# A change to a kernel

A Trainium2 kernel in raw Bass. Each change is traced through the code before it is run; then its result is given, and at the end why.

## The inputs

From the reference program:

~~~python
kernel_name = 'mk_adj_resnorm_d2_adj_768_4b7732'
~~~

The reference program's inputs, by name, type and shape:

~~~text
x: float32 [128, 64, 768]
adj: bool [128, 64, 64]
L0_gnn_W: float32 [12, 768, 64]
L0_gnn_b: float32 [64]
L0_gnn_w_src: float32 [12, 64, 1]
L0_gnn_w_dst: float32 [12, 64, 1]
L0_gnn_H_w: float32 [768, 768]
L0_gnn_H_b: float32 [768]
L1_gnn_Wq: float32 [768, 768]
L1_gnn_bq: float32 [768]
L1_gnn_Wk: float32 [768, 768]
L1_gnn_bk: float32 [768]
L1_gnn_Wv: float32 [768, 768]
L1_gnn_bv: float32 [768]
L1_gnn_Wf: float32 [768, 768]
L1_gnn_bf: float32 [768]
~~~

## The kernel

This version passes the check below. Parts that the changes do not touch are left out, as marked.

~~~python
from contextlib import ExitStack
import concourse.bass as bass
from concourse import mybir
F32 = mybir.dt.float32
F32R = mybir.dt.float32r
U8 = mybir.dt.uint8
I32 = mybir.dt.int32
ALU = mybir.AluOpType
ACT = mybir.ActivationFunctionType
AX_X = mybir.AxisListType.X
P = 128
NODES = 64
D = 768
KC = D // P
HALF = D // 2
HEADS0, E0 = 12, 64
HEADS1, E1 = 6, 128
SCALE1 = float(1.0 / (E1 ** 0.5))
LEAKY = 0.2
MASKED0 = -999.0
MASKED1 = -9000000000000000.0
EPS = 1e-5
RSQRT_SEED = float(0x5F3759DF)
GT = 2
GN = GT * P
def banks(ps):
    return ps[:, :, 0:HALF]
def per_head(sb, heads):
    return sb.rearrange("p (a m) -> p a m", a=heads)
def over(col, heads, n):
    return col.unsqueeze(2).to_broadcast([col.shape[0], heads, n])
def rsqrt_seed(dve, var, v, y, seed, eps, done):
    done(dve.tensor_scalar(v, var, eps, None, ALU.add))
    done(dve.tensor_single_scalar(seed, v.bitcast(I32), 1, ALU.arith_shift_right))
    done(dve.tensor_scalar(y.bitcast(I32), seed, -1.0, RSQRT_SEED, ALU.mult, ALU.add))
def rsqrt_round(dve, v, y, q, r, done):
    done(dve.tensor_tensor(q, y, y, ALU.mult))
    done(dve.tensor_tensor(q, q, v, ALU.mult))
    done(dve.tensor_scalar(r, q, 0.375, -1.25, ALU.mult, ALU.add))
    done(dve.tensor_tensor(r, r, q, ALU.mult))
    done(dve.scalar_tensor_tensor(out=y, in0=r, scalar=1.875, in1=y, op0=ALU.add, op1=ALU.mult))
RSQRT_STEPS = 13
def product(pe, out, left, right):
    terms = [(c, a, b) for c in range(KC) for a, b in ((0, 0), (0, 1), (1, 0))]
    for n, (c, a, b) in enumerate(terms):
        ins = pe.matmul(out, left[a][c], right[b][c], start=(n == 0), stop=(n == len(terms) - 1))
    return ins
def identity(pool, ident, ones, sem_ones, sem_ident):
    pool.wait_ge(sem_ones, 1)
    pool.affine_select(out=ident, in_=ones, compare_op=ALU.is_equal, fill=0.0, base=0,
                       pattern=[[-1, P]], channel_multiplier=1).then_inc(sem_ident, 1)
def two_graph_layers(nc, x, adj, W0, b0, w_src, w_dst, H_t, H_b, Wq, bq, Wk, bk, Wv, bv, Wf, bf, out):
    NT = x.shape[0] // P
    NG = x.shape[0] // GN
    HB = HEADS0 // 2
    EW = E0 + 1
    BLK = 512
    PAIRS = HEADS1 // 2
    PN = 2 * GT
    EARLY = 6
    PREFETCH = 14
    feat_rows = nc.dram_tensor("feat_scratch", list(x.shape), F32).ap()
    gate_rows = nc.dram_tensor("gate_scratch", list(x.shape), F32).ap()
    dst_rows = nc.dram_tensor("dst_scratch", [2, P * HEADS0], F32).ap()
    def tiles(a):
        return a.rearrange("(t p) d -> t p d", p=P)
    def groups(a):
        return a.rearrange("(g t p) d -> g p t d", t=GT, p=P)
    x_t, adj_t, feat_t, gate_t = tiles(x), tiles(adj), tiles(feat_rows), tiles(gate_rows)
    x_g, adj_g, out_g = groups(x), groups(adj), groups(out)
    with ExitStack() as ctx:
        def sem(name):
            return ctx.enter_context(nc.semaphore(name))
        base = -(-nc.sbuf_base // 32) * 32
        def at(offset, name, shape, dt=F32):
            return nc.alloc_sbuf_tensor_at(name, shape, dt, offset=base + offset)
        MAT = KC * D * 4
        wq_hi, wq_lo, wk_hi, wk_lo = (at(n * MAT, name, [P, KC, D], F32R)
                                      for n, name in enumerate(("wq_hi", "wq_lo", "wk_hi", "wk_lo")))
        w0_hi = at(4 * MAT, "w0_hi", [P, KC, 2 * D], F32R)
        w0_lo = at(6 * MAT, "w0_lo", [P, KC, 2 * D], F32R)
        wv_hi, wv_lo, wf_hi, wf_lo = (at((4 + n) * MAT, name, [P, KC, D], F32R)
                                      for n, name in enumerate(("wv_hi", "wv_lo", "wf_hi", "wf_lo")))
        w0_raw = at(6 * MAT, "w0_raw", [P, KC, 2 * D])
        wq_raw, wk_raw, wv_raw, wf_raw = (at(n * MAT, name, [P, KC, D])
                                          for n, name in ((1, "wq_raw"), (3, "wk_raw"), (5, "wv_raw"), (7, "wf_raw")))
        feat_first = at(0, "feat_first", [P, GT, D])
        gate_first = at(GT * D * 4, "gate_first", [P, GT, D])
        BOTH = 8 * MAT
        ident = at(BOTH, "ident", [P, P])
        stats = at(BOTH + 512, "stats", [P, GT, 2, 6])
        mean_var = at(BOTH + 608, "mean_var", [P, GT, 2])
        var, rstd, sq, tmp = (at(BOTH + 640 + 32 * n, name, [P, GT]) for n, name in enumerate(("var", "rstd", "sq", "tmp")))
        seed = at(BOTH + 768, "seed", [P, GT], I32)
        x_even = at(BOTH + 800, "x_even", [P, GT, D])
        S = BOTH + 800 + GT * D * 4
        xT = at(S, "xT", [P, 2, 2, KC, P], F32R)
        wsrc_all = at(S + 12288, "wsrc_all", [P, D])
        wdst_all = at(S + 15360, "wdst_all", [P, D])
        x_tok = at(S + 18432, "x_tok", [P, D])
        th = at(S + 21504, "th", [P, D])
        th_src = at(S + 24576, "th_src", [P, D])
        ones = at(S + 24576, "ones", [P, P])
        Hb_less1 = at(S + 27648, "Hb_less1", [P, D])
        dst_all = at(S + 30720, "dst_all", [P, D])
        th_dst = dst_all
        logits = at(S + 33792, "logits", [P, D])
        probs = logits
        h_one = at(S + 36864, "h_one", [P, 2, HEADS0, EW])
        probsT = at(S + 43104, "probsT", [P, HEADS0, NODES])
        att = at(S + 46176, "att", [P, D])
        feat = at(S + 49248, "feat", [P, D])
        gate = at(S + 52320, "gate", [P, D])
        adj_u8 = at(S + 55392, "adj_u8", [P, 4, NODES], U8)
        not_adj = at(S + 55648, "not_adj", [P, 2, NODES], U8)
# ... lines 116 to 140 left out
        x1_tok = [x_even, x_odd]
        with ExitStack() as banks0:
            ps_hg = banks0.enter_context(nc.psum_tensor("ps_hg", [P, 3 * BLK], F32))
            ps_t = banks0.enter_context(nc.psum_tensor("ps_t", [P, 2, BLK], F32))
            ps_pv = banks0.enter_context(nc.psum_tensor("ps_pv", [P, 2, BLK], F32))
        ps_k, ps_s, ps_pt, ps_c, ps_a0, ps_a1, ps_a2, ps_q = (
            ctx.enter_context(nc.psum_tensor(name, [P, BLK], F32))
            for name in ("ps_k", "ps_s", "ps_pt", "ps_c", "ps_a0", "ps_a1", "ps_a2", "ps_q"))
        ps_a = [ps_a0, ps_a1, ps_a2]
        ps_x = [ps_q, ps_k, ps_s]
        ps_ctx = [ps_c, ps_c, ps_pt]
        v_order = [0, 2, 1, 3]
        v_bank = [0, 1, 2, 0]
        o_bank = [1, 2, 0, 1]
        memsets, ident_ok, fixed, consts_in = (sem(n) for n in ("memsets", "ident_ok", "fixed", "consts_in"))
        w0_in = [sem(f"w0_in{n}") for n in range(2 * KC)]
        w0_rounded, w0_ready = sem("w0_rounded"), sem("w0_ready")
        x_in, xT_done, hi_done, lo_done = (sem(n) for n in ("x_in", "xT_done", "hi_done", "lo_done"))
        adj_in = [sem(f"adj_in{s}") for s in range(4)]
        h_done, g_done, pt_done, pv_done = (sem(n) for n in ("h_done", "g_done", "pt_done", "pv_done"))
        tanh_done, h_copied, mask_done, thdst_done, thsrc_done, dst_done, src_done = (
            sem(n) for n in ("tanh_done", "h_copied", "mask_done", "thdst_done", "thsrc_done", "dst_done", "src_done"))
        dst_stored, dst_in = sem("dst_stored"), sem("dst_in")
        sum_done, leaky_done, masked_done, max_done, shift_done, exp_done, ptc_done = (
            sem(n) for n in ("sum_done", "leaky_done", "masked_done", "max_done", "shift_done", "exp_done", "ptc_done"))
        inv_done, att_done, relu_done, eexp_done, elu_done = (
            sem(n) for n in ("inv_done", "att_done", "relu_done", "eexp_done", "elu_done"))
        z_done, gate_done, feat_stored, gate_stored = (
            sem(n) for n in ("z_done", "gate_done", "feat_stored", "gate_stored"))
        w1_in = [sem(f"w1_in{n}") for n in range(4 * KC)]
        w1_rounded, w1_ready = sem("w1_rounded"), sem("w1_ready")
        cols_in, bf_in, bd_zero = (sem(n) for n in ("cols_in", "bf_in", "bd_zero"))
        x1_in = [sem(f"x1_in{s}") for s in range(2)]
        adj1_in = [sem(f"adj1_in{s}") for s in range(2)]
        stored = [sem(f"stored{s}") for s in range(2)]
        fg_first = [sem(f"fg_first{t}") for t in range(GT)]
        fg_in, delta_done, gated_done, mixed = (sem(n) for n in ("fg_in", "delta_done", "gated_done", "mixed"))
        in_stat, in_mv, in_newton, x1_ready = (sem(n) for n in ("in_stat", "in_mv", "in_newton", "x1_ready"))
        x1T_done, x1hi_done, x1lo_done = (sem(n) for n in ("x1T_done", "x1hi_done", "x1lo_done"))
        v_done, v_copied, o_done, o_added = (sem(n) for n in ("v_done", "v_copied", "o_done", "o_added"))
        q_done, q_copied, k_done, k_copied, s_done = (
            sem(n) for n in ("q_done", "q_copied", "k_done", "k_copied", "s_done"))
        bias_mask, logit_done, max1_done, exp1_done, inv1_done, probs_done = (
            sem(n) for n in ("bias_mask", "logit_done", "max1_done", "exp1_done", "inv1_done", "probs_done"))
        pt1_done, ptc_act, ptc_dve, c_done, c_hi, c_lo = (
            sem(n) for n in ("pt1_done", "ptc_act", "ptc_dve", "c_done", "c_hi", "c_lo"))
        biased, stat_done, mv_done, newton, norm_done = (
            sem(n) for n in ("biased", "stat_done", "mv_done", "newton", "norm_done"))
        block = ctx.enter_context(nc.Block())
        def graph(g):
            return slice(g * NODES, (g + 1) * NODES)
        def copy_block(copy, buf, t, g, signal):
            s = graph(g)
            out_ = probs1T[s, buf, :, s].rearrange("p (h t) n -> p h t n", t=GT)[:, :, t, :]
            src_ = ps_pt[t * NODES:(t + 1) * NODES, 0:2 * P].rearrange("p (h n) -> p h n", h=2)[:, :, s]
            copy(out_, src_).then_inc(signal, 1)
        w0_chunks = [(src_, c, raw[:, c, cols], w0_hi[:, c, cols], w0_lo[:, c, cols])
                     for src_, raw, cols in ((W0, w0_raw, slice(0, D)), (H_t, w0_raw, slice(D, 2 * D))) for c in range(KC)]
        w1_chunks = [(src_, c, raw[:, c, :], hi[:, c, :], lo[:, c, :])
                     for src_, raw, hi, lo in ((Wq, wq_raw, wq_hi, wq_lo), (Wk, wk_raw, wk_hi, wk_lo),
                                               (Wv, wv_raw, wv_hi, wv_lo), (Wf, wf_raw, wf_hi, wf_lo))
                     for c in range(KC)]
        EARLY_W1 = 2 * KC
        def load_chunk(sp, chunk, signal):
            src_, c, raw, _, _ = chunk
            sp.dma_start(raw, src_[c * P:(c + 1) * P, :]).then_inc(signal, 16)
        def w0_round(act, n):
            _, _, raw, hi, _ = w0_chunks[n]
            act.wait_ge(w0_in[n], 16)
            act.copy(hi, raw).then_inc(w0_rounded, 1)
        def w0_rest(dve, n):
            _, _, raw, hi, lo = w0_chunks[n]
            dve.wait_ge(w0_rounded, n + 1)
            dve.tensor_tensor(lo, raw, hi.bitcast(F32), ALU.subtract).then_inc(w0_ready, 1)
        def w1_round(act, n):
            _, _, raw, hi, _ = w1_chunks[n]
            act.wait_ge(w1_in[n], 16)
            act.copy(hi, raw).then_inc(w1_rounded, 1)
        def w1_rest(dve, n):
            _, _, raw, hi, lo = w1_chunks[n]
            dve.wait_ge(w1_rounded, n + 1)
            dve.tensor_tensor(lo, raw, hi.bitcast(F32), ALU.subtract).then_inc(w1_ready, 1)
        @block.sync
        def _(sp):
            def load_x(T):
                sp.dma_start(x_tok[:, :], x_t[T]).then_inc(x_in, 16)
            def load_adj(T):
                sp.dma_start(adj_u8[:, T % 4, :], adj_t[T]).then_inc(adj_in[T % 4], 16)
            def store_gate(T):
                sp.wait_ge(gate_done, 2 * (T + 1))
                sp.dma_start(gate_t[T], gate[:, :]).then_inc(gate_stored, 16)
            def store_feat(T):
                sp.wait_ge(elu_done, T + 1)
                sp.dma_start(feat_t[T], feat[:, :]).then_inc(feat_stored, 16)
            def spread_dst(T):
                sp.wait_ge(dst_done, T + 1)
                if T >= 1:
                    sp.wait_ge(sum_done, T)
                sp.dma_start(dst_rows[T % 2].rearrange("(p a) -> p a", p=P), dst[:, :]).then_inc(dst_stored, 16)
                sp.wait_ge(dst_stored, 16 * (T + 1))
                for g in range(2):
                    sp.dma_start(dst_all[graph(g), :],
                                 dst_rows[T % 2][g * D:(g + 1) * D].partition_broadcast(NODES)).then_inc(dst_in, 16)
            load_x(0)
            for n in range(KC):
                load_chunk(sp, w0_chunks[n], w0_in[n])
            for T in range(2):
                load_adj(T)
            for n in range(KC, 2 * KC):
                load_chunk(sp, w0_chunks[n], w0_in[n])
            for out_, row in ((wdst_all, w_dst), (wsrc_all, w_src), (b_less1, b0), (Hb_less1, H_b)):
                sp.dma_start(out_[:, :], row.partition_broadcast(P)).then_inc(consts_in, 16)
            sp.wait_ge(xT_done, 1)
            load_x(1)
            for T in range(NT):
                if T >= 1:
                    store_gate(T - 1)
                if T + 2 < NT:
                    sp.wait_ge(xT_done, T + 2)
                    load_x(T + 2)
                    sp.wait_ge(mask_done, T + 1)
                    load_adj(T + 2)
                spread_dst(T)
                if T >= 2:
                    store_feat(T - 2)
                if T == EARLY - 1:
                    sp.dma_start(x1_tok[0][:, :, :], x_g[0]).then_inc(x1_in[0], 16)
                    for t in range(GT):
                        sp.wait_ge(feat_stored, 16 * (t + 1))
                        sp.wait_ge(gate_stored, 16 * (t + 1))
                        sp.dma_start(feat_first[:, t, :], feat_t[t]).then_inc(fg_first[t], 16)
                        sp.dma_start(gate_first[:, t, :], gate_t[t]).then_inc(fg_first[t], 16)
                if PREFETCH <= T < PREFETCH + EARLY_W1:
                    n = T - PREFETCH
                    if n == 0:
                        sp.wait_ge(gated_done, GT)
                        sp.wait_ge(mixed, GT)
                    load_chunk(sp, w1_chunks[n], w1_in[n])
            sp.wait_ge(xT_done, NT)
            sp.dma_start(adj1_u8[:, 0], adj_g[0]).then_inc(adj1_in[0], 16)
            sp.dma_start(adj1_u8[:, 1], adj_g[1]).then_inc(adj1_in[1], 16)
            for col, bias in ((bq_col, bq), (bk_col, bk), (bv_col, bv)):
                sp.dma_start(col[:, :], bias).then_inc(cols_in, 16)
            sp.wait_ge(g_done, NT)
            for n in range(EARLY_W1, 4 * KC):
                load_chunk(sp, w1_chunks[n], w1_in[n])
            store_gate(NT - 1)
            store_feat(NT - 2)
            def feat_and_gate(G, t):
                sp.wait_ge(feat_stored, 16 * (GT * G + t + 1))
                sp.wait_ge(gate_stored, 16 * (GT * G + t + 1))
                sp.dma_start(feat_in[:, :], feat_t[GT * G + t]).then_inc(fg_in, 16)
                sp.dma_start(gate_in[:, :], gate_t[GT * G + t]).then_inc(fg_in, 16)
            sp.wait_ge(src_done, NT)
            sp.wait_ge(z_done, NT)
            feat_and_gate(1, 0)
# ... lines 297 to 306 left out
                    sp.wait_ge(mixed, GT * (G + 2))
                    feat_and_gate(G + 2, 0)
                for t in range(GT):
                    sp.wait_ge(norm_done, GT * G + t + 1)
                    sp.dma_start(out_g[G][:, t, :], x1_tok[s][:, t, :]).then_inc(stored[s], 16)
                if G + 2 < NG:
                    sp.dma_start(adj1_u8[:, s], adj_g[G + 2]).then_inc(adj1_in[s], 16)
                    sp.wait_ge(stored[s], 16 * GT * (G // 2 + 1))
                    sp.dma_start(x1_tok[s][:, :, :], x_g[G + 2]).then_inc(x1_in[s], 16)
                    sp.wait_ge(mixed, GT * (G + 2) + 1)
                    feat_and_gate(G + 2, 1)
            for s in range(2):
                sp.wait_ge(stored[s], 16 * GT * (NG // 2))
        @block.gpsimd
        def _(pool):
            pool.memset(ones[:, :], 1.0).then_inc(memsets, 1)
            identity(pool, ident[:, :], ones[:, :], memsets, ident_ok)
            pool.wait_ge(consts_in, 64)
            pool.tensor_scalar(b_less1[:, :], b_less1[:, :], -1.0, None, ALU.add).then_inc(memsets, 1)
            def gated(G, t, feat_, gate_):
                pool.wait_ge(x1_in[G % 2], 16 * (G // 2 + 1))
                if G == 0:
                    pool.wait_ge(fg_first[t], 32)
                else:
                    pool.wait_ge(fg_in, 32 * (GT * (G - 1) + t + 1))
                pool.tensor_tensor(feat_, feat_, x1_tok[G % 2][:, t, :], ALU.subtract).then_inc(delta_done, 1)
                pool.wait_ge(delta_done, GT * G + t + 1)
                pool.tensor_tensor(feat_, feat_, gate_, ALU.mult).then_inc(gated_done, 1)
            for T in range(NT):
                pool.wait_ge(thdst_done, T + 1)
                pool.wait_ge(ident_ok, 1)
                if T >= 1:
                    pool.wait_ge(src_done, T)
                pool.tensor_tensor(th_src[:, :], th[:, :], wsrc_all[:, :], ALU.mult).then_inc(thsrc_done, 1)
                if EARLY <= T < EARLY + GT:
                    t = T - EARLY
                    gated(0, t, feat_first[:, t, :], gate_first[:, t, :])
            pool.wait_ge(src_done, NT)
            pool.wait_ge(xT_done, NT)
            pool.memset(probs1T[:, :, :, :], 0.0).then_inc(bd_zero, 1)
            for t in range(GT):
                gated(1, t, feat_in[:, :], gate_in[:, :])
            pool.wait_ge(bf_in, 16)
            for G in range(NG):
                s = G % 2
                pool.wait_ge(x1T_done, 3 * (G + 1))
                for t in range(GT):
                    pool.tensor_tensor(x1_tok[s][:, t, :], x1_tok[s][:, t, :], bf_all[:, :], ALU.add).then_inc(biased, 1)
                if 1 <= G < NG - 1:
                    for t in range(GT):
                        gated(G + 1, t, feat_in[:, :], gate_in[:, :])
        @block.scalar
        def _(act):
            def round_x(T):
                act.wait_ge(xT_done, T + 1)
                if T >= 2:
                    act.wait_ge(g_done, T - 1)
                act.copy(xT[:, T % 2, 0, :, :].rearrange("p (b c) n -> p b (c n)", b=2), banks(ps_t)).then_inc(hi_done, 1)
            def copy_probs(T):
                act.wait_ge(pt_done, T + 1)
                if T >= 1:
                    act.wait_ge(pv_done, T)
                for parity in range(2):
                    for g in range(2):
                        out_ = probsT[graph(g), :, :].rearrange("p (b c two) n -> p b c two n", b=2, two=2)
                        pair = banks(ps_t)[graph(parity), :, :].rearrange("p b (c n) -> p b c n", c=KC // 2)
                        ins = act.copy(out_[:, :, :, parity, :], pair[:, :, :, graph(g)])
                ins.then_inc(ptc_done, 1)
            def gate_of(T):
                act.wait_ge(z_done, T + 1)
                act.activation(gate[:, :], gate[:, :], ACT.Tanh, scale=0.5).then_inc(gate_done, 1)
                act.wait_ge(gate_done, 2 * T + 1)
                act.activation(gate[:, :], gate[:, :], ACT.Copy, scale=0.5, bias=0.5).then_inc(gate_done, 1)
            def mask_of(T):
                act.wait_ge(adj_in[T % 4], 16 * (T // 4 + 1))
                if T >= 2:
                    act.wait_ge(masked_done, T - 1)
                act.activation(not_adj[:, T % 2, :], adj_u8[:, T % 4, :], ACT.Copy, scale=-1.0, bias=1.0).then_inc(mask_done, 1)
            def tanh_h(T):
                act.wait_ge(h_done, T + 1)
                if T >= 1:
                    act.wait_ge(thdst_done, T)
                    act.wait_ge(thsrc_done, T)
                act.activation(th[:, :], ps_hg[:, 0:D], ACT.Tanh).then_inc(tanh_done, 1)
            def exp_scores(T):
                act.wait_ge(shift_done, T + 1)
                act.activation(probs[:, :], logits[:, :], ACT.Exp).then_inc(exp_done, 1)
            def elu_exp(T):
                act.wait_ge(att_done, T + 1)
                if T >= 1:
                    act.wait_ge(feat_stored, 16 * T)
                act.activation(feat[:, :], att[:, :], ACT.Relu, scale=-1.0, bias=-1.0).then_inc(relu_done, 1)
                act.wait_ge(relu_done, T + 1)
                act.activation(feat[:, :], feat[:, :], ACT.Exp, scale=-1.0).then_inc(eexp_done, 1)
            round_x(0)
            for n in range(2 * KC):
                w0_round(act, n)
            for T in range(NT):
                if T >= 2:
                    copy_probs(T - 2)
                if T >= 1:
                    gate_of(T - 1)
                mask_of(T)
                if T + 1 < NT:
                    round_x(T + 1)
                tanh_h(T)
                if T >= 1:
                    exp_scores(T - 1)
                if T >= 2:
                    elu_exp(T - 2)
                if PREFETCH < T <= PREFETCH + EARLY_W1:
                    w1_round(act, T - PREFETCH - 1)
            def round_x1(G):
                for n in range(3):
                    act.wait_ge(x1T_done, 3 * G + n + 1)
                    act.copy(x1T_hi[:, 2 * n:2 * n + 2, :],
                             ps_x[n][:, :].rearrange("p (c n) -> p c n", c=2)).then_inc(x1hi_done, 1)
            def heads_out(dst_, ps, col, j, signal):
                for h in range(2):
                    a = 2 * j + h
                    act.activation(dst_[h], ps[:, h * GN:(h + 1) * GN], ACT.Identity,
                                   bias=col[:, a:a + 1]).then_inc(signal, 1)
            def bias_of_mask(G):
                act.wait_ge(adj1_in[G % 2], 16 * (G // 2 + 1))
                if G >= 1:
                    act.wait_ge(logit_done, PAIRS * G)
                act.activation(mask[:, :, :], adj1_u8[:, G % 2], ACT.Copy, scale=-MASKED1, bias=MASKED1).then_inc(bias_mask, 1)
            def q_out(G, j):
                act.wait_ge(q_done, PAIRS * G + j + 1)
                heads_out([qT[:, j % 2, h, :] for h in range(2)], ps_q, bq_col, j, q_copied)
            def k_out(G, j):
                act.wait_ge(k_done, PAIRS * G + j + 1)
                heads_out([kT[:, h, :] for h in range(2)], ps_k, bk_col, j, k_copied)
            def exps(G, j):
                act.wait_ge(max1_done, PAIRS * G + j + 1)
                for k in range(PN):
                    act.activation(scores_sb[:, k, :], scores_sb[:, k, :], ACT.Exp, bias=neg_max1[:, k:k + 1],
                                   accum_out=row_sum1[:, k:k + 1]).then_inc(exp1_done, 1)
            def value_out(G, k):
                n = v_order[k]
                act.wait_ge(v_done, 2 * GT * G + k + 1)
                act.copy(v_tok[:, n // 2, (n % 2) * HALF:(n % 2 + 1) * HALF],
                         ps_a[v_bank[k]][:, 0:HALF]).then_inc(v_copied, 1)
            def probs_out(G, j):
                act.wait_ge(pt1_done, PAIRS * G + j + 1)
                for g in range(2):
                    copy_block(act.copy, (G + j) % 2, 0, g, ptc_act)
            def context_hi(G, j):
                act.wait_ge(c_done, PAIRS * G + j + 1)
                heads_out([cT_hi[:, 2 * j + h, :] for h in range(2)], ps_ctx[j], bv_col, j, c_hi)
# ... lines 457 to 465 left out
            for n in range(3):
                w1_round(act, EARLY_W1 + n)
            k_out(0, 0)
            elu_exp(NT - 2)
            copy_probs(NT - 1)
            for n in range(3, KC):
                w1_round(act, EARLY_W1 + n)
            for G in range(NG):
                if G >= 1:
# ... lines 475 to 486 left out
                if G == 0:
                    for n in range(KC, KC + 3):
                        w1_round(act, EARLY_W1 + n)
                k_out(G, 2)
                if G == 0:
# ... lines 492 to 496 left out
                value_out(G, 2)
                if G == 0:
                    for n in range(KC + 3, 2 * KC):
                        w1_round(act, EARLY_W1 + n)
                    act.wait_ge(feat_stored, 16 * NT)
                    act.wait_ge(gate_stored, 16 * NT)
                context_hi(G, 0)
                probs_out(G, 2)
                value_out(G, 3)
                context_hi(G, 1)
                context_hi(G, 2)
                if G + 1 < NG:
                    round_x1(G + 1)
        @block.vector
        def _(dve):
            def rest_x(T):
                dve.wait_ge(hi_done, T + 1)
                dve.tensor_tensor(xT[:, T % 2, 1, :, :].rearrange("p (b c) n -> p b (c n)", b=2), banks(ps_t),
                                  xT[:, T % 2, 0, :, :].bitcast(F32).rearrange("p (b c) n -> p b (c n)", b=2),
                                  ALU.subtract).then_inc(lo_done, 1)
            def softmax_scores(T):
                dve.wait_ge(dst_in, 32 * (T + 1))
                dve.wait_ge(src_done, T + 1)
                if T >= 1:
                    dve.wait_ge(pt_done, T)
                dve.tensor_tensor(per_head(logits[:, :], HEADS0), dst_all[:, :].rearrange("p (m a) -> p a m", a=HEADS0),
                                  over(src[:, T % 2, :], HEADS0, NODES), ALU.add).then_inc(sum_done, 1)
                dve.wait_ge(sum_done, T + 1)
                dve.scalar_tensor_tensor(out=logits[:, :], in0=logits[:, :], scalar=LEAKY, in1=logits[:, :],
                                         op0=ALU.mult, op1=ALU.max).then_inc(leaky_done, 1)
                dve.wait_ge(leaky_done, T + 1)
                dve.wait_ge(mask_done, T + 1)
                dve.copy_predicated(
                    per_head(logits[:, :], HEADS0),
                    not_adj[:, T % 2, :].unsqueeze(1).to_broadcast([P, HEADS0, NODES]),
                    masked[:, 0:1].unsqueeze(2).to_broadcast([P, HEADS0, NODES])).then_inc(masked_done, 1)
                dve.wait_ge(masked_done, T + 1)
                dve.tensor_reduce(neg_max[:, :], per_head(logits[:, :], HEADS0), AX_X, ALU.max,
                                  negate=True).then_inc(max_done, 1)
                dve.wait_ge(max_done, T + 1)
                dve.tensor_tensor(per_head(logits[:, :], HEADS0), per_head(logits[:, :], HEADS0),
                                  over(neg_max[:, :], HEADS0, NODES), ALU.add).then_inc(shift_done, 1)
            def dst_scores(T):
                dve.wait_ge(tanh_done, T + 1)
                dve.tensor_tensor(th_dst[:, :], th[:, :], wdst_all[:, :], ALU.mult).then_inc(thdst_done, 1)
                dve.wait_ge(thdst_done, T + 1)
                if T >= 1:
                    dve.wait_ge(dst_stored, 16 * T)
                dve.tensor_reduce(dst[:, :], per_head(th_dst[:, :], HEADS0), AX_X, ALU.add).then_inc(dst_done, 1)
            def attention(T):
                pv = ps_pv[:, :, 0:HB * EW].rearrange("p b (a e) -> p b a e", e=EW)
                dve.wait_ge(pv_done, T + 1)
                dve.reciprocal(row_inv[:, :, :], pv[:, :, :, E0]).then_inc(inv_done, 1)
                dve.wait_ge(inv_done, T + 1)
                dve.tensor_tensor(att[:, :].rearrange("p (b a e) -> p b a e", b=2, e=E0), pv[:, :, :, 0:E0],
                                  row_inv[:, :, :].unsqueeze(3).to_broadcast([P, 2, HB, E0]),
                                  ALU.mult).then_inc(att_done, 1)
            def bias_h(T):
                dve.wait_ge(h_done, T + 1)
                dve.wait_ge(tanh_done, T + 1)
                if T >= 2:
                    dve.wait_ge(pv_done, T - 1)
                dve.tensor_tensor(h_one[:, T % 2, :, 0:E0], per_head(ps_hg[:, 0:D], HEADS0),
                                  b_less1[:, :].unsqueeze(1).to_broadcast([P, HEADS0, E0]),
                                  ALU.add).then_inc(h_copied, 1)
            def src_scores(T):
                dve.wait_ge(thsrc_done, T + 1)
                dve.tensor_reduce(src[:, T % 2, :], per_head(th_src[:, :], HEADS0), AX_X, ALU.add).then_inc(src_done, 1)
            def bias_g(T):
                dve.wait_ge(g_done, T + 1)
                if T >= 1:
                    dve.wait_ge(gate_stored, 16 * T)
                dve.tensor_tensor(gate[:, :], ps_hg[:, D:2 * D], Hb_less1[:, :], ALU.add).then_inc(z_done, 1)
            def elu(T):
                dve.wait_ge(eexp_done, T + 1)
                dve.scalar_tensor_tensor(out=feat[:, :], in0=att[:, :], scalar=-1.0, in1=feat[:, :],
                                         op0=ALU.max, op1=ALU.add).then_inc(elu_done, 1)
            def counted(signal, start):
                n = [start]
                def done(ins):
                    n[0] += 1
                    ins.then_inc(signal, 1)
                    dve.wait_ge(signal, n[0])
                return done
            def rstd_start(signal, count):
                done = counted(signal, count * RSQRT_STEPS)
                rsqrt_seed(dve, mean_var[:, :, 1], var[:, :], rstd[:, :], seed[:, :], EPS, done)
                rsqrt_round(dve, var[:, :], rstd[:, :], sq[:, :], tmp[:, :], done)
            def rstd_end(signal, count):
                rsqrt_round(dve, var[:, :], rstd[:, :], sq[:, :], tmp[:, :], counted(signal, count * RSQRT_STEPS + 8))
            def mix(G, t, feat_):
                x_ = x1_tok[G % 2][:, t, :]
                dve.wait_ge(gated_done, GT * G + t + 1)
                dve.scalar_tensor_tensor(out=x_, in0=x_, scalar=2.0, in1=feat_, op0=ALU.mult,
                                         op1=ALU.add).then_inc(mixed, 1)
                dve.wait_ge(mixed, GT * G + t + 1)
                for n in range(2):
                    ins = dve.bn_stats(stats[:, t, n, :], x1_tok[G % 2][:, t, n * HALF:(n + 1) * HALF])
                ins.then_inc(in_stat, 1)
            def input_moments(G):
                dve.wait_ge(in_stat, GT * (G + 1))
                for t in range(GT):
                    dve.bn_aggr(mean_var[:, t, :], stats[:, t]).then_inc(in_mv, 1)
                dve.wait_ge(in_mv, GT * (G + 1))
            def input_norm(G):
                for t in range(GT):
                    dve.tensor_scalar(x1_tok[G % 2][:, t, :], x1_tok[G % 2][:, t, :], mean_var[:, t, 0:1],
                                      rstd[:, t:t + 1], ALU.subtract, ALU.mult).then_inc(x1_ready, 1)
# ... lines 605 to 612 left out
            for T in range(NT):
# ... lines 614 to 617 left out
                dst_scores(T)
                if T >= 2:
                    attention(T - 2)
                bias_h(T)
                src_scores(T)
                bias_g(T)
                if T >= 2:
                    elu(T - 2)
                if EARLY + 1 <= T < EARLY + 1 + GT:
                    t = T - EARLY - 1
                    mix(0, t, feat_first[:, t, :])
                elif T == EARLY + 1 + GT:
                    input_moments(0)
                    rstd_start(in_newton, 0)
                elif T == EARLY + 2 + GT:
                    rstd_end(in_newton, 0)
                    input_norm(0)
                if PREFETCH < T <= PREFETCH + EARLY_W1:
                    w1_rest(dve, T - PREFETCH - 1)
            def rest_x1(G):
                for n in range(3):
                    dve.wait_ge(x1hi_done, 3 * G + n + 1)
                    dve.tensor_tensor(x1T_lo[:, 2 * n:2 * n + 2, :],
                                      ps_x[n][:, :].rearrange("p (c n) -> p c n", c=2),
                                      x1T_hi[:, 2 * n:2 * n + 2, :].bitcast(F32), ALU.subtract).then_inc(x1lo_done, 1)
            def logits_of(G, j):
                dve.wait_ge(s_done, PAIRS * G + j + 1)
                if j == 0:
                    dve.wait_ge(bias_mask, G + 1)
                else:
                    dve.wait_ge(pt1_done, PAIRS * G + j)
                dve.scalar_tensor_tensor(
                    out=scores_sb.rearrange("p (h t) m -> p h t m", t=GT),
                    in0=ps_s[:, 0:2 * P].rearrange("p (h t m) -> p h t m", h=2, t=GT),
                    scalar=SCALE1, in1=mask[:, :, :].unsqueeze(1).to_broadcast([P, 2, GT, NODES]),
                    op0=ALU.mult, op1=ALU.add).then_inc(logit_done, 1)
                dve.wait_ge(logit_done, PAIRS * G + j + 1)
                dve.tensor_reduce(neg_max1[:, :], scores_sb[:, :, :], AX_X, ALU.max, negate=True).then_inc(max1_done, 1)
            def normalise(G, j):
                dve.wait_ge(exp1_done, PN * (PAIRS * G + j + 1))
                dve.reciprocal(row_inv1[:, :], row_sum1[:, :]).then_inc(inv1_done, 1)
                dve.wait_ge(inv1_done, PAIRS * G + j + 1)
                dve.tensor_tensor(scores_sb[:, :, :], scores_sb[:, :, :], over(row_inv1[:, :], PN, NODES),
                                  ALU.mult).then_inc(probs_done, 1)
            def probs_out(G, j):
                dve.wait_ge(pt1_done, PAIRS * G + j + 1)
                for g in range(2):
                    copy_block(dve.tensor_copy, (G + j) % 2, 1, g, ptc_dve)
            def context_lo(G, j):
                dve.wait_ge(c_hi, 2 * (PAIRS * G + j + 1))
                for h in range(2):
                    a = 2 * j + h
                    dve.scalar_tensor_tensor(out=cT_lo[:, a, :], in0=ps_ctx[j][:, h * GN:(h + 1) * GN],
                                             scalar=bv_col[:, a:a + 1], in1=cT_hi[:, a, :].bitcast(F32),
                                             op0=ALU.add, op1=ALU.subtract).then_inc(c_lo, 1)
# ... lines 673 to 675 left out
            for n in range(3):
                w1_rest(dve, EARLY_W1 + n)
            elu(NT - 2)
            for n in range(3, KC):
                w1_rest(dve, EARLY_W1 + n)
            attention(NT - 1)
            for G in range(NG):
# ... lines 683 to 693 left out
                if G == 0:
                    mix(1, 0, feat_in[:, :])
                    for n in range(KC, KC + 3):
                        w1_rest(dve, EARLY_W1 + n)
                elif G + 1 < NG:
                    mix(G + 1, 1, feat_in[:, :])
# ... lines 700 to 714 left out
                if G == 0:
                    for n in range(KC + 3, 2 * KC):
                        w1_rest(dve, EARLY_W1 + n)
                context_lo(G, 1)
                context_lo(G, 2)
# ... lines 720 to 722 left out
                for n in range(2 * GT):
                    t, cols = n // 2, slice((n % 2) * HALF, (n % 2 + 1) * HALF)
                    x_ = x1_tok[G % 2][:, t, cols]
                    dve.wait_ge(o_done, 2 * GT * G + n + 1)
                    dve.tensor_tensor(x_, ps_a[o_bank[n]][:, 0:HALF], x_, ALU.add).then_inc(o_added, 1)
                    dve.wait_ge(o_added, 2 * GT * G + n + 1)
                    ins = dve.bn_stats(stats[:, t, n % 2, :], x_)
                ins.then_inc(stat_done, 1)
                dve.wait_ge(stat_done, G + 1)
                for t in range(GT):
                    dve.bn_aggr(mean_var[:, t, :], stats[:, t]).then_inc(mv_done, 1)
                dve.wait_ge(mv_done, GT * (G + 1))
                rstd_start(newton, G)
                rstd_end(newton, G)
                for t in range(GT):
                    dve.tensor_scalar(x1_tok[G % 2][:, t, :], x1_tok[G % 2][:, t, :], mean_var[:, t, 0:1],
                                      rstd[:, t:t + 1], ALU.subtract, ALU.mult).then_inc(norm_done, 1)
        @block.tensor
        def _(pe):
            def transpose_x(T):
                pe.wait_ge(x_in, 16 * (T + 1))
                if T >= 3:
                    pe.wait_ge(ptc_done, T - 2)
                for c in range(KC):
                    ins = pe.transpose(banks(ps_t)[:, c // 3, (c % 3) * P:(c % 3 + 1) * P],
                                       x_tok[:, c * P:(c + 1) * P], ident[:, :])
                ins.then_inc(xT_done, 1)
            def project(k, T):
                cols = slice(k * BLK, (k + 1) * BLK)
                left = [[xT[:, T % 2, part, c, :] for c in range(KC)] for part in range(2)]
                right = [[t[:, c, cols] for c in range(KC)] for t in (w0_hi, w0_lo)]
                for c in range(KC):
                    if T == 0:
                        pe.wait_ge(w0_ready, (0 if k == 0 else KC) + c + 1)
                    for n, (a, b) in enumerate(((0, 0), (0, 1), (1, 0))):
                        ins = pe.matmul(ps_hg[:, cols], left[a][c], right[b][c], start=(c == 0 and n == 0),
                                        stop=(c == KC - 1 and n == 2))
                return ins
            def transpose_probs(T):
                pe.wait_ge(exp_done, T + 1)
                if T + 2 < NT:
                    pe.wait_ge(lo_done, T + 3)
                if T >= 1:
                    pe.wait_ge(ptc_done, T)
                for c in range(KC):
                    ins = pe.transpose(banks(ps_t)[:, c // 3, (c % 3) * P:(c % 3 + 1) * P],
                                       probs[:, c * P:(c + 1) * P], ident[:, :])
                ins.then_inc(pt_done, 1)
            def values(T):
                pe.wait_ge(ident_ok, 1)
                pe.wait_ge(ptc_done, T + 1)
                if T >= 1:
                    pe.wait_ge(att_done, T)
                for a in range(HEADS0):
                    col = (a % HB) * EW
                    for g in range(2):
                        ins = pe.matmul(ps_pv[graph(g), a // HB, col:col + EW], probsT[graph(g), a, :],
                                        h_one[graph(g), T % 2, a, :], start=True, stop=True)
                ins.then_inc(pv_done, 1)
            pe.wait_ge(ident_ok, 1)
            transpose_x(0)
            for T in range(NT):
                pe.wait_ge(lo_done, T + 1)
                if T >= 1:
                    pe.wait_ge(h_copied, T)
                project(0, T)
                if T + 1 < NT:
                    transpose_x(T + 1)
                if T >= 1:
                    pe.wait_ge(z_done, T)
                project(1, T).then_inc(h_done, 1)
                if T >= 2:
                    values(T - 2)
                project(2, T).then_inc(g_done, 1)
                if T >= 1:
                    transpose_probs(T - 1)
            def transpose_x1(G):
                pe.wait_ge(x1_ready, GT * (G + 1))
                if G == 0:
                    pe.wait_ge(h_copied, NT)
                for n in range(3):
                    if G == 0 and n == 2:
                        pe.wait_ge(z_done, NT)
                    for c in range(2):
                        for t in range(GT):
                            ins = pe.transpose(ps_x[n][:, c * GN + t * P:c * GN + (t + 1) * P],
                                               x1_tok[G % 2][:, t, (2 * n + c) * P:(2 * n + c + 1) * P], ident[:, :])
                    ins.then_inc(x1T_done, 1)
            def nodes(T, t):
                return [[a[:, c, t * P:(t + 1) * P] for c in range(KC)] for a in T]
            def weights(hi, lo, cols):
                return [[w[:, c, cols] for c in range(KC)] for w in (hi, lo)]
            x1T, cT = (x1T_hi, x1T_lo), (cT_hi, cT_lo)
            all_nodes = [[a[:, c, :] for c in range(KC)] for a in x1T]
            def heads(hi, lo, ps, j, signal):
                for h in range(2):
                    a = 2 * j + h
                    ins = product(pe, ps[:, h * GN:(h + 1) * GN], weights(hi, lo, slice(a * E1, (a + 1) * E1)), all_nodes)
                ins.then_inc(signal, 1)
            def query(G, j):
                if j > 0:
                    pe.wait_ge(q_copied, 2 * (PAIRS * G + j))
                heads(wq_hi, wq_lo, ps_q, j, q_done)
            def key(G, j):
                if j > 0:
                    pe.wait_ge(k_copied, 2 * (PAIRS * G + j))
                heads(wk_hi, wk_lo, ps_k, j, k_done)
            def scores(G, j):
                pe.wait_ge(q_copied, 2 * (PAIRS * G + j + 1))
                pe.wait_ge(k_copied, 2 * (PAIRS * G + j + 1))
                for h in range(2):
                    for t in range(GT):
                        for g in range(2):
                            n = slice(t * P + g * NODES, t * P + (g + 1) * NODES)
                            k = h * GT + t
                            ins = pe.matmul(ps_s[g * NODES:(g + 1) * NODES, k * NODES:(k + 1) * NODES],
                                            qT[:, j % 2, h, n], kT[:, h, n], start=True, stop=True)
                ins.then_inc(s_done, 1)
            def transpose_probs1(G, j):
                pe.wait_ge(probs_done, PAIRS * G + j + 1)
                for h in range(2):
                    ins = pe.transpose(ps_pt[:, h * P:(h + 1) * P],
                                       scores_sb[:, h * GT:(h + 1) * GT, :].rearrange("p t m -> p (t m)"), ident[:, :])
                ins.then_inc(pt1_done, 1)
            def value(G, k):
                n = v_order[k]
# ... lines 849 to 857 left out
            def context(G, j):
# ... lines 859 to 863 left out
                for h in range(2):
                    for t in range(GT):
                        a = 2 * j + h
                        ins = pe.matmul(ps_ctx[j][:, h * GN + t * P:h * GN + (t + 1) * P],
                                        v_tok[:, t, a * E1:(a + 1) * E1], probs1T[:, (G + j) % 2, h * GT + t, :],
                                        start=True, stop=True)
                ins.then_inc(c_done, 1)
            def output(G, n):
                if G == 0:
# ... lines 873 to 879 left out
                for c in range(KC):
                    if n == 0 and c % 2 == 0:
                        pe.wait_ge(c_lo, 2 * (PAIRS * G + c // 2 + 1))
                    for k, (a, b) in enumerate(((0, 0), (0, 1), (1, 0))):
                        ins = pe.matmul(ps_a[o_bank[n]][:, 0:HALF], left[a][c], right[b][c],
                                        start=(c == 0 and k == 0), stop=(c == KC - 1 and k == 2))
                ins.then_inc(o_done, 1)
            pe.wait_ge(w1_ready, EARLY_W1)
            transpose_x1(0)
            for G in range(NG):
# ... lines 890 to 922 left out
def kernel(x, adj, L0_gnn_W, L0_gnn_b, L0_gnn_w_src, L0_gnn_w_dst, L0_gnn_H_w, L0_gnn_H_b, L1_gnn_Wq, L1_gnn_bq,
# ... lines 924 to 927 left out
    B, N, _ = x.shape
    def head_columns(bias):
        return np.ascontiguousarray(np.asarray(bias).reshape(HEADS1, E1).T)
# ... lines 931 to 945 left out
    args = [nc.dram_tensor(n, a.shape, mybir.dt.from_np(a.dtype), kind="ExternalInput").ap()
            for n, a in arrays.items()]
    args.append(nc.dram_tensor("out", (B * N, D), F32, kind="ExternalOutput").ap())
# ... lines 949 to 952 left out
~~~

## The check

Each version is built for the chip and then run in the instruction-level simulator with its race detector on. The run must end, and the outputs must be finite and agree with the reference within bounds. A version can fail by a data race, a semaphore race, a deadlock, NaN or inf, wrong values, a read of memory that it has not written, or a refusal by the build. The simulator fills memory that was never written with NaN and refuses most reads of bytes that still belong to an earlier tile.

## Change 1, to the kernel above

~~~diff
--- before.py
+++ after.py
@@ -4,6 +4,7 @@
 F32 = mybir.dt.float32
 F32R = mybir.dt.float32r
 U8 = mybir.dt.uint8
+U16 = mybir.dt.uint16
 I32 = mybir.dt.int32
 ALU = mybir.AluOpType
 ACT = mybir.ActivationFunctionType
@@ -95,6 +96,10 @@
         x_even = at(BOTH + 800, "x_even", [P, GT, D])
         S = BOTH + 800 + GT * D * 4
         xT = at(S, "xT", [P, 2, 2, KC, P], F32R)
+        xT_raw = at(S, "xT_raw", [P, 2, 2, KC, P])
+        xT_half = at(S, "xT_half", [P, 2, 2, D, 2], U16)
+        planes = at(3 * MAT + 4 * D * 4, "planes", [P, 2, D], U16)
+        planesT = at(3 * MAT + 5 * D * 4, "planesT", [P, 2, D], U16)
         wsrc_all = at(S + 12288, "wsrc_all", [P, D])
         wdst_all = at(S + 15360, "wdst_all", [P, D])
         x_tok = at(S + 18432, "x_tok", [P, D])
@@ -155,7 +160,8 @@
         memsets, ident_ok, fixed, consts_in = (sem(n) for n in ("memsets", "ident_ok", "fixed", "consts_in"))
         w0_in = [sem(f"w0_in{n}") for n in range(2 * KC)]
         w0_rounded, w0_ready = sem("w0_rounded"), sem("w0_ready")
-        x_in, xT_done, hi_done, lo_done = (sem(n) for n in ("x_in", "xT_done", "hi_done", "lo_done"))
+        x_in, split_done, turned, joined, hi_done, lo_done = (
+            sem(n) for n in ("x_in", "split_done", "turned", "joined", "hi_done", "lo_done"))
         adj_in = [sem(f"adj_in{s}") for s in range(4)]
         h_done, g_done, pt_done, pv_done = (sem(n) for n in ("h_done", "g_done", "pt_done", "pv_done"))
         tanh_done, h_copied, mask_done, thdst_done, thsrc_done, dst_done, src_done = (
@@ -241,23 +247,32 @@
                 for g in range(2):
                     sp.dma_start(dst_all[graph(g), :],
                                  dst_rows[T % 2][g * D:(g + 1) * D].partition_broadcast(NODES)).then_inc(dst_in, 16)
+            def turn_x(T):
+                sp.wait_ge(split_done, T + 1)
+                if T >= 1:
+                    sp.wait_ge(joined, T)
+                sp.dma_start_transpose(planesT.rearrange("p h (c n) -> p (h c) n", n=P),
+                                       planes.rearrange("p h (c d) -> p (h c) d", d=P)).then_inc(turned, 16)
             load_x(0)
             for n in range(KC):
                 load_chunk(sp, w0_chunks[n], w0_in[n])
+            turn_x(0)
+            load_x(1)
             for T in range(2):
                 load_adj(T)
             for n in range(KC, 2 * KC):
                 load_chunk(sp, w0_chunks[n], w0_in[n])
             for out_, row in ((wdst_all, w_dst), (wsrc_all, w_src), (b_less1, b0), (Hb_less1, H_b)):
                 sp.dma_start(out_[:, :], row.partition_broadcast(P)).then_inc(consts_in, 16)
-            sp.wait_ge(xT_done, 1)
-            load_x(1)
+            turn_x(1)
+            load_x(2)
             for T in range(NT):
                 if T >= 1:
                     store_gate(T - 1)
                 if T + 2 < NT:
-                    sp.wait_ge(xT_done, T + 2)
-                    load_x(T + 2)
+                    turn_x(T + 2)
+                    if T + 3 < NT:
+                        load_x(T + 3)
                     sp.wait_ge(mask_done, T + 1)
                     load_adj(T + 2)
                 spread_dst(T)
@@ -270,13 +285,17 @@
                         sp.wait_ge(gate_stored, 16 * (t + 1))
                         sp.dma_start(feat_first[:, t, :], feat_t[t]).then_inc(fg_first[t], 16)
                         sp.dma_start(gate_first[:, t, :], gate_t[t]).then_inc(fg_first[t], 16)
-                if PREFETCH <= T < PREFETCH + EARLY_W1:
+                if T == NT - 1:
+                    sp.wait_ge(joined, NT)
+                    for n in range(EARLY_W1 - 2, EARLY_W1):
+                        load_chunk(sp, w1_chunks[n], w1_in[n])
+                if PREFETCH <= T < PREFETCH + EARLY_W1 - 2:
                     n = T - PREFETCH
                     if n == 0:
                         sp.wait_ge(gated_done, GT)
                         sp.wait_ge(mixed, GT)
                     load_chunk(sp, w1_chunks[n], w1_in[n])
-            sp.wait_ge(xT_done, NT)
+            sp.wait_ge(split_done, NT)
             sp.dma_start(adj1_u8[:, 0], adj_g[0]).then_inc(adj1_in[0], 16)
             sp.dma_start(adj1_u8[:, 1], adj_g[1]).then_inc(adj1_in[1], 16)
             for col, bias in ((bq_col, bq), (bk_col, bk), (bv_col, bv)):
@@ -321,6 +340,14 @@
         def _(pool):
             pool.memset(ones[:, :], 1.0).then_inc(memsets, 1)
             identity(pool, ident[:, :], ones[:, :], memsets, ident_ok)
+            def split_x(T):
+                pool.wait_ge(x_in, 16 * (T + 1))
+                if T >= 1:
+                    pool.wait_ge(turned, 16 * T)
+                pool.tensor_copy(planes[:, :, :],
+                                 x_tok[:, :].bitcast(U16).rearrange("p (d h) -> p h d", h=2)).then_inc(split_done, 1)
+            split_x(0)
+            split_x(1)
             pool.wait_ge(consts_in, 64)
             pool.tensor_scalar(b_less1[:, :], b_less1[:, :], -1.0, None, ALU.add).then_inc(memsets, 1)
             def gated(G, t, feat_, gate_):
@@ -333,6 +360,8 @@
                 pool.wait_ge(delta_done, GT * G + t + 1)
                 pool.tensor_tensor(feat_, feat_, gate_, ALU.mult).then_inc(gated_done, 1)
             for T in range(NT):
+                if T + 2 < NT:
+                    split_x(T + 2)
                 pool.wait_ge(thdst_done, T + 1)
                 pool.wait_ge(ident_ok, 1)
                 if T >= 1:
@@ -342,7 +371,7 @@
                     t = T - EARLY
                     gated(0, t, feat_first[:, t, :], gate_first[:, t, :])
             pool.wait_ge(src_done, NT)
-            pool.wait_ge(xT_done, NT)
+            pool.wait_ge(split_done, NT)
             pool.memset(probs1T[:, :, :, :], 0.0).then_inc(bd_zero, 1)
             for t in range(GT):
                 gated(1, t, feat_in[:, :], gate_in[:, :])
@@ -358,10 +387,12 @@
         @block.scalar
         def _(act):
             def round_x(T):
-                act.wait_ge(xT_done, T + 1)
+                act.wait_ge(turned, 16 * (T + 1))
                 if T >= 2:
                     act.wait_ge(g_done, T - 1)
-                act.copy(xT[:, T % 2, 0, :, :].rearrange("p (b c) n -> p b (c n)", b=2), banks(ps_t)).then_inc(hi_done, 1)
+                act.copy(xT_half[:, T % 2, 1, :, :].rearrange("p d h -> p h d"), planesT[:, :, :]).then_inc(joined, 1)
+                act.wait_ge(joined, T + 1)
+                act.copy(xT[:, T % 2, 0, :, :], xT_raw[:, T % 2, 1, :, :]).then_inc(hi_done, 1)
             def copy_probs(T):
                 act.wait_ge(pt_done, T + 1)
                 if T >= 1:
@@ -414,8 +445,10 @@
                     exp_scores(T - 1)
                 if T >= 2:
                     elu_exp(T - 2)
-                if PREFETCH < T <= PREFETCH + EARLY_W1:
+                if PREFETCH < T <= PREFETCH + EARLY_W1 - 2:
                     w1_round(act, T - PREFETCH - 1)
+            for n in range(EARLY_W1 - 2, EARLY_W1):
+                w1_round(act, n)
             def round_x1(G):
                 for n in range(3):
                     act.wait_ge(x1T_done, 3 * G + n + 1)
@@ -511,8 +544,7 @@
         def _(dve):
             def rest_x(T):
                 dve.wait_ge(hi_done, T + 1)
-                dve.tensor_tensor(xT[:, T % 2, 1, :, :].rearrange("p (b c) n -> p b (c n)", b=2), banks(ps_t),
-                                  xT[:, T % 2, 0, :, :].bitcast(F32).rearrange("p (b c) n -> p b (c n)", b=2),
+                dve.tensor_tensor(xT[:, T % 2, 1, :, :], xT_raw[:, T % 2, 1, :, :], xT[:, T % 2, 0, :, :].bitcast(F32),
                                   ALU.subtract).then_inc(lo_done, 1)
             def softmax_scores(T):
                 dve.wait_ge(dst_in, 32 * (T + 1))
@@ -632,8 +664,10 @@
                 elif T == EARLY + 2 + GT:
                     rstd_end(in_newton, 0)
                     input_norm(0)
-                if PREFETCH < T <= PREFETCH + EARLY_W1:
+                if PREFETCH < T <= PREFETCH + EARLY_W1 - 2:
                     w1_rest(dve, T - PREFETCH - 1)
+            for n in range(EARLY_W1 - 2, EARLY_W1):
+                w1_rest(dve, n)
             def rest_x1(G):
                 for n in range(3):
                     dve.wait_ge(x1hi_done, 3 * G + n + 1)
@@ -739,14 +773,6 @@
                                       rstd[:, t:t + 1], ALU.subtract, ALU.mult).then_inc(norm_done, 1)
         @block.tensor
         def _(pe):
-            def transpose_x(T):
-                pe.wait_ge(x_in, 16 * (T + 1))
-                if T >= 3:
-                    pe.wait_ge(ptc_done, T - 2)
-                for c in range(KC):
-                    ins = pe.transpose(banks(ps_t)[:, c // 3, (c % 3) * P:(c % 3 + 1) * P],
-                                       x_tok[:, c * P:(c + 1) * P], ident[:, :])
-                ins.then_inc(xT_done, 1)
             def project(k, T):
                 cols = slice(k * BLK, (k + 1) * BLK)
                 left = [[xT[:, T % 2, part, c, :] for c in range(KC)] for part in range(2)]
@@ -760,8 +786,6 @@
                 return ins
             def transpose_probs(T):
                 pe.wait_ge(exp_done, T + 1)
-                if T + 2 < NT:
-                    pe.wait_ge(lo_done, T + 3)
                 if T >= 1:
                     pe.wait_ge(ptc_done, T)
                 for c in range(KC):
@@ -780,14 +804,11 @@
                                         h_one[graph(g), T % 2, a, :], start=True, stop=True)
                 ins.then_inc(pv_done, 1)
             pe.wait_ge(ident_ok, 1)
-            transpose_x(0)
             for T in range(NT):
                 pe.wait_ge(lo_done, T + 1)
                 if T >= 1:
                     pe.wait_ge(h_copied, T)
                 project(0, T)
-                if T + 1 < NT:
-                    transpose_x(T + 1)
                 if T >= 1:
                     pe.wait_ge(z_done, T)
                 project(1, T).then_inc(h_done, 1)
~~~

### Trace

1. The diff in order.
- New U16 dtype; `xT_raw` and `xT_half` over xT's bytes; `planes` and `planesT` at 3*MAT + 4*D*4 and + 5*D*4.
- `xT_done` goes; `split_done`, `turned`, `joined` arrive.
- SP: `turn_x`, a DMA transpose; x loads move one trip earlier; w1 chunks 10 and 11 move to trip NT-1; a late wait becomes `split_done`.
- Pool: `split_x`, and the wait before the `probs1T` memset.
- ACT: `round_x` from `planesT`; w1 rounding bounds.
- DVE: `rest_x` in place; w1 bounds.
- PE: `transpose_x` removed, and with it one wait in `transpose_probs`.

2. Bytes of the new names. MAT = 6*768*4 = 18432. `planes` is 2*768*2 = 3072 bytes = D*4, so it covers exactly chunk 4 of `wk_raw`/`wk_lo`, and `planesT` chunk 5. These are w1 chunks 10 and 11, since Wk starts at index 6. `feat_first` and `gate_first` end at 12288, and w0 starts at 4*MAT. Chunks 0 to 9 write raw bytes in 1*MAT and in chunks 0 to 3 of 3*MAT. No printed layer-0 buffer meets the planes; lines 116 to 140 are partly left out. `xT_half` is 2*2*768*2*2 = 12288 bytes, the size of xT.

3. Is the transpose legal? The Trainium skill's DMA page requires HWDGE, an SBUF destination, 2-byte elements, partitions in multiples of 16 and 32-byte alignment. SP issues it, `planesT` is SBUF U16, there are 128 partitions, and `base` is rounded to 32 with 55296+15360 a multiple of 32. The page names bf16 and fp16 as examples of the 2-byte rule; uint16 has the same width. Only one stream transposes, and `joined` serialises its members, so the two-stream corruption does not arise. Both views are [128, 12, 128]: "(h c)" merges since the h step 768 is 6*128. The intended result is planesT[d, hc, n] = planes[n, hc, d]; the skill does not say how the builder reads a three-dimensional transpose, so this remains a small risk.

4. Is the value rebuilt? `x_tok.bitcast(U16)` as "(d h) -> h d" puts half 0 of each word in plane 0. ACT writes plane h into `xT_half[:, T%2, 1, d, h]`, the same half, with d = c*128+n, which matches `[KC, P]`. Integers below 65536 are exact in fp32 engines, so the join restores the bits. Then hi = round(raw) and lo = raw - hi, and `lo` overwrites `raw` at the same addresses in a two-input op, one element over itself. The PE still receives both parts written through F32R names.

5. Does x_tok get overwritten early? SP: `load_x(0)`; `turn_x(0)` waits `split_done` 1, then `load_x(1)`; `turn_x(1)` waits 2, then `load_x(2)`. In trip T, `turn_x(T + 2)` waits `split_done` T+3 before `load_x(T + 3)`. Each load follows the split of the preceding tile, and that split waited for x_in 16*(its index+1), so x_in also has one DMA in flight. The last load is NT-1 in trip NT-4, and `T + 3 < NT` stops there.

6. planes and planesT. `split_x(T)` waits `turned` 16*T, so transpose T-1 has read planes. `turn_x(T)` waits `joined` T, so ACT has read planesT for T-1. ACT's join for T-1 waited `turned` 16*T, hence two transposes never share the semaphore in flight.

7. xT reuse. For T >= 2 `round_x` waits `g_done` T-1, meaning `project(2, T-2)` completed, and PE had waited `lo_done` T-1, so DVE's accesses of T-2 are covered too. ACT's own read after write is held by `joined` T+1. DVE waits `hi_done`, which follows it.

8. Do the moved waits form a cycle at the start? Pool does `split_x(0)`, `split_x(1)`, then consts. `split_x(1)` needs x_in 32 and `turned` 16; SP issues both before the constants without waiting for Pool beyond split 0. `turn_x(1)` needs `joined` 1, which ACT gives from `turned` 16. In trip 0, `turn_x(2)` needs `split_done` 3 (Pool trip 0 start) and `joined` 2; ACT reaches `round_x(1)` after w0 rounding and `mask_of(0)`, whose loads were issued earlier.

9. Middle trip, T = 10. SP's `turn_x(12)` needs `split_done` 13, given by Pool at its trip 10 start from x_in 208 and `turned` 192, both SP trip 9. It needs `joined` 12 from ACT trip 10, which needs `turned` 192 and `g_done` 10, from PE trip 9. ACT's earlier waits there include `pt_done` 9, `z_done` 10 and `masked_done` 9, resting on older tiles. `spread_dst(10)` comes later, and nothing it waits for depends on SP's own later work. No cycle appears in the printed lines.

10. Removed waits. `transpose_probs` waited `lo_done` T+3 because `ps_t` also held x; now only probabilities live there, and `ptc_done` T guards the ACT read of the previous tile. `ident_ok` still precedes PE's loop. The late `split_done` NT waits come as early as Pool trip NT-3, much sooner than `xT_done` NT. Could `probs1T` or `adj1_u8` now start too soon? On Pool, `src_done` NT stands first; on SP, `spread_dst(NT-1)` has waited `dst_done` NT. Both imply `h_done` NT, later than the old point.

11. w1 chunks 10 and 11. SP trip NT-1 waits `joined` NT before loading over planes, covering ACT's read, and through `turned` and `split_done` the DMA and Pool accesses. The loop issues 0 to 9 for T = 14 to 23. ACT and DVE handle 0 to 9 in the loop and 10, 11 straight after, so `w1_rounded` n+1 still counts in order. Does ACT, blocked after its loop, starve SP? SP's trip NT-1 needs `gate_done` 2*(NT-1), `dst_done` NT, `sum_done` NT-1 and `elu_done` NT-2, all from loop trips. PE's `w1_ready` 12 still arrives.

12. No fault is found. The riskiest new access is the three-dimensional SBUF transpose reusing planes and planesT; `sp.wait_ge(joined, T)`, with the `split_done` and `turned` waits, closes its hazards, and matching shapes support its mapping. The leftover doubt is the builder's view of that transpose, and a pass is forecast.

Verdict before the run: it passes the check (chance of passing: 79 in 100).

### Result

The version read memory that it had not written, or went out of bounds.

~~~text
RuntimeError: Attempt to read data for sbuf tensor xT_raw_76 (id: 33) accessed memory that's potentially conflicting with
  - xT_half_77 (line 77, 
~~~

## Why change 1 failed

Another version passed the same check. Against the failing version:

~~~diff
--- before.py
+++ after.py
@@ -97,7 +97,6 @@
         S = BOTH + 800 + GT * D * 4
         xT = at(S, "xT", [P, 2, 2, KC, P], F32R)
         xT_raw = at(S, "xT_raw", [P, 2, 2, KC, P])
-        xT_half = at(S, "xT_half", [P, 2, 2, D, 2], U16)
         planes = at(3 * MAT + 4 * D * 4, "planes", [P, 2, D], U16)
         planesT = at(3 * MAT + 5 * D * 4, "planesT", [P, 2, D], U16)
         wsrc_all = at(S + 12288, "wsrc_all", [P, D])
@@ -390,7 +389,8 @@
                 act.wait_ge(turned, 16 * (T + 1))
                 if T >= 2:
                     act.wait_ge(g_done, T - 1)
-                act.copy(xT_half[:, T % 2, 1, :, :].rearrange("p d h -> p h d"), planesT[:, :, :]).then_inc(joined, 1)
+                act.copy(xT_raw[:, T % 2, 1].rearrange("p c n -> p (c n)").bitcast(U16).rearrange("p (d h) -> p h d", h=2),
+                         planesT[:, :, :]).then_inc(joined, 1)
                 act.wait_ge(joined, T + 1)
                 act.copy(xT[:, T % 2, 0, :, :], xT_raw[:, T % 2, 1, :, :]).then_inc(hi_done, 1)
             def copy_probs(T):
~~~

The rule comes from the check and the message: bytes last written under one tensor name may not, for most reads, be read under another allocated over them, even at the same addresses. In this diff three names cover them: `xT`, `xT_raw` and `xT_half`, all at offset `S`.

In `round_x(0)`, ACT writes the joined words through `xT_half[:, T % 2, 1, :, :]`, waits `joined` 1, then reads `xT_raw[:, T % 2, 1, :, :]`. No instruction ever writes under `xT_raw`, so that read finds bytes belonging to `xT_half`, as the message says. The message is cut off before it names the reader. It is likely this second `act.copy`, since the DVE read in `rest_x` follows it through `hi_done`.

The repair drops `xT_half` and writes through `xT_raw[...]...bitcast(U16)`. Position (d, h) is U16 element 2d+h in both forms, and slot and part match, so addresses, waits and order stay the same. It gives the read a writer under its own name; no data hazard is removed.

On a chip (not run) an operand is a start address with steps and counts, as the Trainium skill's SBUF page has it, and `act.wait_ge(joined, T + 1)` orders the pair. The read would find the joined words, so only the checker objects.

The trace in hindsight. Step 4 went wrong. It noted that ACT "writes plane h into `xT_half[:, T%2, 1, d, h]`" and then reasoned that "the join restores the bits". It assumed that equal addresses make the later read of `xT_raw` good, and never looked for a write under that name. Step 2 likewise compared only the byte sizes of `xT_half` and xT.

A search of the diff for `xT_raw` shows one allocation, one ACT read and one DVE read, and no write. The unchanged aliases show the safe habit: `w0_raw` is filled by DMA and read as `w0_raw`, while `w0_lo` is written and read as `w0_lo`; `probs` and `th_dst` are the same object as `logits` and `dst_all`.

Step 12 put the leftover doubt on the transpose view, which the passing version keeps unchanged. The semaphore counts, load order and chunk numbers in steps 5 to 11 hold on recount.

To carry over. When a change lays several tensor names over the same bytes, list for each name its writes and reads: under this check most reads need an earlier write under that same name, and a different dtype of the same data can be reached by `bitcast` of that tensor.
